# A change to a kernel

A Trainium2 kernel in raw Bass for eight cores. Each change is traced through the code before it is run; then its result is given, and at the end why.

## The inputs

From the reference program:

~~~python
kernel_name = 'mk_seq_postln_d1_jaxref_1024_d92851'
def setup_inputs(seed: int = 0):
    np.random.seed(seed)
    _w = jnp.asarray
    def _L0_attn_setup():
        import jax, jax.numpy as jnp
        import numpy as np
        import math
        D_MODEL = 1024
        N_HEADS = 16
        D_K = D_MODEL // N_HEADS
        MAX_REL = 32
        key = jax.random.key(seed)
        ks = jax.random.split(key, 8)
        B, S = (8, 1024)
        x = jax.random.normal(ks[0], (B, S, D_MODEL), dtype=jnp.float32)
        scale = 1.0 / math.sqrt(D_MODEL)
        Wq = jax.random.normal(ks[1], (D_MODEL, D_MODEL), dtype=jnp.float32) * scale
        Wk = jax.random.normal(ks[2], (D_MODEL, D_MODEL), dtype=jnp.float32) * scale
        Wv = jax.random.normal(ks[3], (D_MODEL, D_MODEL), dtype=jnp.float32) * scale
        Wo = jax.random.normal(ks[4], (D_MODEL, D_MODEL), dtype=jnp.float32) * scale
        b_o = jnp.zeros((D_MODEL,), dtype=jnp.float32)
        rel_k_emb = jax.random.normal(ks[5], (2 * MAX_REL + 1, D_K), dtype=jnp.float32) * 0.02
        rel_v_emb = jax.random.normal(ks[6], (2 * MAX_REL + 1, D_K), dtype=jnp.float32) * 0.02
        return {'x': x, 'Wq': Wq, 'Wk': Wk, 'Wv': Wv, 'Wo': Wo, 'b_o': b_o, 'rel_k_emb': rel_k_emb, 'rel_v_emb': rel_v_emb}
    _L0_attn_in = _L0_attn_setup()
    def _L0_ffn_setup():
        import jax, jax.numpy as jnp
        import numpy as np
        B, S, D_MODEL, D_HIDDEN = (4, 2048, 1024, 4096)
        def act_quant(x):
            scale = 127.0 / jnp.clip(jnp.max(jnp.abs(x), axis=-1, keepdims=True), 1e-05)
            return jnp.clip(jnp.round(x * scale), -128, 127) / scale
        def weight_quant(w):
            scale = 1.0 / jnp.clip(jnp.mean(jnp.abs(w)), 1e-05)
            return jnp.clip(jnp.round(w * scale), -1, 1) / scale
        def bit_linear(x, w):
            xq = x + jax.lax.stop_gradient(act_quant(x) - x)
            wq = w + jax.lax.stop_gradient(weight_quant(w) - w)
            return jnp.einsum('bsd,hd->bsh', xq, wq)
        def depthwise_conv1d(x_bcl, w, b):
            y = jax.lax.conv_general_dilated(x_bcl, w, window_strides=(1,), padding=[(1, 1)], dimension_numbers=('NCH', 'OIH', 'NCH'), feature_group_count=x_bcl.shape[1])
            return y + b[None, :, None]
        key = jax.random.key(seed)
        ks = jax.random.split(key, 5)
        lim1 = 1.0 / np.sqrt(D_MODEL)
        lim2 = 1.0 / np.sqrt(D_HIDDEN)
        limc = 1.0 / np.sqrt(3.0)
        return {'x': jax.random.normal(ks[0], (B, S, D_MODEL), dtype=jnp.float32), 'w1': jax.random.uniform(ks[1], (D_HIDDEN, D_MODEL), jnp.float32, -lim1, lim1), 'conv_w': jax.random.uniform(ks[2], (D_HIDDEN, 1, 3), jnp.float32, -limc, limc), 'conv_b': jax.random.uniform(ks[3], (D_HIDDEN,), jnp.float32, -limc, limc), 'w2': jax.random.uniform(ks[4], (D_MODEL, D_HIDDEN), jnp.float32, -lim2, lim2)}
    _L0_ffn_in = _L0_ffn_setup()
    _d = {
        "L0_attn_x": _L0_attn_in["x"],
        "L0_attn_Wq": _L0_attn_in["Wq"],
        "L0_attn_Wk": _L0_attn_in["Wk"],
        "L0_attn_Wv": _L0_attn_in["Wv"],
        "L0_attn_Wo": _L0_attn_in["Wo"],
        "L0_attn_b_o": _L0_attn_in["b_o"],
        "L0_attn_rel_k_emb": _L0_attn_in["rel_k_emb"],
        "L0_attn_rel_v_emb": _L0_attn_in["rel_v_emb"],
        "L0_ffn_w1": _L0_ffn_in["w1"],
        "L0_ffn_conv_w": _L0_ffn_in["conv_w"],
        "L0_ffn_conv_b": _L0_ffn_in["conv_b"],
        "L0_ffn_w2": _L0_ffn_in["w2"],
    }
    _x0 = _d["L0_attn_x"]
    _d["L0_attn_x"] = jax.random.normal(jax.random.fold_in(jax.random.key(seed), 1), (8, 2048, 1024), dtype=_x0.dtype)
    del _x0
    return _d
~~~

## The kernel

This version passes the check below. Parts that the changes do not touch are left out, as marked.

~~~python
import numpy as np
import concourse.bass as bass
import concourse.mybir as mybir
from contextlib import ExitStack
from concourse.bass_utils import run_bass_kernel_spmd
F32 = mybir.dt.float32
BF16 = mybir.dt.bfloat16
FP8 = mybir.dt.float8e4
AF = mybir.ActivationFunctionType
ALU = mybir.AluOpType
AX = mybir.AxisListType.X
RND_C = 1.5 * 2 ** 23
LOW = -3.0e38
S, D, H, DH = 2048, 1024, 16, 4096
NT, KC, HC = S // 128, D // 128, DH // 128
NPAIR = 32
# ... lines 17 to 19 left out
WIN = 192
CW = WIN + 96
CPAD = 8 * CW + 96
# ... lines 23 to 28 left out
class Prog:
# ... lines 30 to 47 left out
        self.w2_in = dt("w2_in", [DH, D], F32, kind="ExternalInput")
# ... lines 49 to 56 left out
    def _sbuf(self):
        nc = self.nc
        arena = nc.alloc_sbuf_tensor("arena", [128, SB_BYTES], mybir.dt.uint8)
        base = nc.lookup_mloc(arena).addr
        top = [base]
        def at(name, cols, dtype, alias=None, rows=128):
            n = (cols * mybir.dt.size(dtype) + 31) & ~31
            off = top[0] if alias is None else alias
            if alias is None:
                top[0] += n
            return nc.alloc_sbuf_tensor_at(name, [rows, cols], dtype, offset=off)
        o_kt, o_qt, o_vh, o_vl, o_a = (base + 32768 * i for i in range(5))
        o_w = o_a + 65536
        top[0] = o_w
        self.kt = at("kt", 8 * S, BF16, o_kt)
        self.qt = at("qt", 8 * S, BF16, o_qt)
# ... lines 73 to 78 left out
        K = 1024
        self.pt = at("pt", NPT * 1024, BF16, o_a)
        self.pw = at("pw", 8 * WIN, BF16, o_a + 12 * K)
        self.ut = at("ut", 2 * 1024, BF16, o_a + 15 * K)
        self.mrow = at("mrow", 2 * 512, BF16, o_a + 19 * K)
        self.mcol = at("mcol", 512, BF16, o_a + 21 * K)
        self.rec = at("rec", 512, F32, o_a + 22 * K)
# ... lines 86 to 92 stand in the diff
        self.bob = at("bob", D, F32, o_w)
        self.wo = at("wo", KC * D, BF16, o_a + 32 * K)
# ... lines 95 to 97 left out
        self.xq2 = at("xq2", HC * 512, BF16, o_qt)
        self.xqt = at("xqt", KC * S, BF16, o_vh)
        self.h2 = at("h2", HC * 512, F32, o_a)
# ... lines 101 to 110 stand in the diff
        self.rkt = at("rkt", 65, F32, o_qt + 640)
        self.rvd_st = at("rvd_st", 64, F32, o_qt + 928)
        self.ident = at("ident", 128, BF16)
        self.identf = at("identf", 128, F32)
        self.gk = at("gk", WIN, BF16)
# ... lines 116 to 122 stand in the diff
        self.epsc = at("epsc", 1, F32)
        self.n2s = at("n2s", 16, F32)
        self.wsum = at("wsum", 64, F32)
        self.sw = at("sw", 10, F32)
        self.st = at("st", 2 * 22, F32, nc.lookup_mloc(self.gk).addr)
# ... lines 128 to 130 left out
    def _psum(self):
# ... lines 132 to 134 left out
        self.psm = nc.alloc_psum_tensor("psm", [128, 512], F32)
# ... lines 136 to 139 left out
    def _count(self):
        self.ej, n = {}, 0
        for i in range(4):
            self.ej["F", 0, i] = n
            n += 1
# ... lines 145 to 156 stand in the diff
            if 1 <= a <= NPAIR and s == 2:
                self.ej["M", a - 1, 0] = n
# ... lines 159 to 162 left out
    def rbank(self, j):
        return self.bank(j % 3)
    def ebank(self, j):
        return self.bank(3 + j % 3)
    def window(self, t):
        return (32 if t == 0 else 0), (160 if t == NT - 1 else WIN)
# ... lines 169 to 193 left out
    def dve_consts(self, e):
# ... lines 195 to 202 left out
        e.memset(self.rvd[:, 64:128], 0.0)
        e.memset(self.sel[1][:, :], 1.0)
# ... lines 205 to 217 stand in the diff
        e.tensor_scalar(self.gk[:, 128:191], self.rkt[:, 1:64], self.rkt[:, 64:65], None, ALU.subtract)
        e.tensor_sub(self.dmix[96:128, :], self.rv64[96:128, :], self.rv0[96:128, :])
# ... lines 220 to 287 left out
    def act_proj(self, e):
        s = self.sem
        for i in range(0, ABS_AT, 2):
            e.wait_ge(s["proj_ps"], i + 1)
            e.activation(self.proj_dst(i), self.bank(i % 8), AF.Copy,
                         scale=1.0 if i < 32 else 0.125).then_inc(s["proj_act"], 1)
# ... lines 294 to 305 left out
    def load_w(self, e, i, sem):
# ... lines 307 to 310 left out
        else:
            hc = i - 32
            e.dma_start(out=o, in_=self.w2_in[hc * 128:(hc + 1) * 128, :]).then_inc(sem, 16)
    def dve_proj(self, e):
# ... lines 315 to 324 left out
        for i in range(64, 96):
            tt, hf = (i - 64) // 2, i % 2
# ... lines 327 to 335 left out
    def pe_rel(self, e, pr, i):
        s = self.sem
        j = self.ej["F", pr, i]
        if j >= 3:
            e.wait_ge(s["e_done"], j - 2)
        hs = slice(i // 2 * 64, i // 2 * 64 + 64)
        for k in range(2):
            q = self.q0(pr) + (i % 2 * 2 + k) * 128
# ... lines 344 to 405 stand in the diff
        j = self.ej["W", pr, i]
        hs = slice(hp * 64, hp * 64 + 64)
        e.wait_ge(s["e_done"], j - 2)
        for k in range(2):
# ... lines 410 to 427 stand in the diff
        m.then_inc(s["e_ps"], 1)
    def pe_av(self, e, pr, u):
        s = self.sem
        e.wait_ge(s["e_done"], self.ej["S", pr, u] + 2)
# ... lines 432 to 435 left out
        for kind, c0, c1 in self.kinds(pr // 8, u):
# ... lines 437 to 443 left out
        for hp in range(2):
# ... lines 445 to 449 left out
        for hp in range(2):
# ... lines 451 to 456 left out
    def pe_attention(self, e):
# ... lines 458 to 463 left out
        for i in range(4):
            self.pe_rel(e, 0, i)
# ... lines 466 to 479 stand in the diff
                j = self.ej["ws", 0, 0]
                e.wait_ge(s["e_done"], j - 2)
                e.wait_ge(s["w_sc"], 1)
                e.matmul(self.ebank(j)[:, 0:2], self.onesf[:, :], self.sw[:, 6:8],
                         start=True, stop=True).then_inc(s["e_ps"], 1)
# ... lines 485 to 491 left out
    def act_rel(self, e, pr, i):
        s = self.sem
        j = self.ej["F", pr, i]
        e.wait_ge(s["e_ps"], j + 1)
        if pr >= 2 and i == 0:
            e.wait_ge(s["f_out"], 32 * (pr - 1))
        o = ((pr % 2) * 8 + 2 * i) * WIN
        e.activation(self.fbuf[:, o:o + 2 * WIN], self.ebank(j)[:, 0:2 * WIN], AF.Copy).then_inc(s["e_done"], 1)
    def act_exp(self, e, pr, u, hp):
# ... lines 501 to 506 left out
        e.activation(self.pt[:, o:o + 512], self.ebank(j), AF.Exp).then_inc(s["e_done"], 1)
    def act_window(self, e, pr, i):
        s = self.sem
        j, hp = self.ej["W", pr, i], i // 2
# ... lines 511 to 520 stand in the diff
        e.wait_ge(s["e_ps"], j + 1)
        if pr >= 2:
            e.wait_ge(s["av"], pr - 1)
        o = pr % 2 * 512
        e.activation(self.mrow[:, o:o + 512], self.ebank(j), AF.Copy).then_inc(s["e_done"], 1)
# ... lines 526 to 531 left out
    def act_inv(self, e, pr):
        s = self.sem
        e.wait_ge(s["ln"], 2 * pr + 1)
        e.activation(self.rec[:, :], self.rec[:, :], AF.Exp, scale=-1.0).then_inc(s["ln"], 1)
    def act_attention(self, e):
        s = self.sem
        e.wait_ge(s["proj_dve"], 96 - ABS_AT // 2)
        for i in range(4):
            self.act_rel(e, 0, i)
# ... lines 541 to 546 stand in the diff
                self.act_ln(e, b - 1)
            if 0 <= b < NPAIR:
# ... lines 549 to 556 stand in the diff
                self.act_mrow(e, a - 1)
            if T == WS_AT + 2:
                j = self.ej["ws", 0, 0]
                e.wait_ge(s["e_ps"], j + 1)
                e.activation(self.sw[:, 8:10], self.ebank(j)[:, 0:2], AF.Copy).then_inc(s["e_done"], 1)
    def mxcol(self, pr, hp, tl, c):
        return ((pr % 2 * 2 + hp) * 4 + tl) * 6 + c
    def dve_max(self, e, T):
        s = self.sem
        pr, st = divmod(T, 16)
        tl, c = divmod(st, 4)
        g = pr // 8
        edge = 128 * (4 * g + tl) - 32
        for hp in range(2):
# ... lines 571 to 573 left out
            e.wait_ge(s["r_ps"], j + 1)
# ... lines 575 to 577 left out
            if k < 512:
                n = o + c + (2 if tl == 0 else 1) if k == 0 else o + g + 1
                r = e.reduce_max(self.mx[:, n:n + 1], b[:, k:512], axis=AX)
# ... lines 581 to 595 stand in the diff
        e.tensor_add(far, far, dl).then_inc(s["m"], 1)
        if pr:
            e.wait_ge(s["e_ps"], self.ej["M", pr - 1, 0] + 1)
        e.tensor_copy(col(2), dl.rearrange("p (h t) -> p h t", t=4)).then_inc(s["m"], 1)
# ... lines 600 to 609 stand in the diff
        e.wait_ge(s["ln"], 2 * pr + 2)
        q = self.q0(pr)
        e.tensor_mul(self.qt[:, q:q + 512], self.psc[:, :], self.rec[:, :]).then_inc(s["nrm"], 1)
    def dve_attention(self, e):
# ... lines 614 to 620 left out
        e.memset(self.pw[:, :], 0.0).then_inc(s["a_set"], 1)
        e.wait_ge(s["a_set"], 1)
        for T in range(NSTEP + 2):
            a, st = divmod(T, 16)
            b, u = divmod(T - LAG, 16)
# ... lines 626 to 636 stand in the diff
            if u == 1 and b >= 1:
# ... lines 638 to 643 left out
            if T == WS_AT:
                e.wait_ge(s["w_abs"], 64)
                e.reduce_sum(self.sw[:, 6:8], self.wsum[:, :].rearrange("p (a c) -> p a c", c=32),
                             axis=AX).then_inc(s["w_sc"], 1)
# ... lines 648 to 698 left out
        for hp in range(2):
# ... lines 700 to 726 left out
        for hp in range(2):
# ... lines 728 to 844 left out
    def act_norm1(self, e):
        s = self.sem
        for i in range(NT + 1):
# ... lines 848 to 854 left out
            if i >= 1:
# ... lines 856 to 859 left out
                e.activation(self.qtmp[:, (i - 1) % 2 * D: (i - 1) % 2 * D + D], self.xr[(i - 1) % 5][:, :], AF.Identity,
                             bias=self.rndc[:, :], scale=self.st1(i - 1, 19)).then_inc(s["qt1"], 1)
    def f1bank(self, f):
        return (self.pss[0][:, 0:512], self.pss[0][:, 512:1024], self.pss[1][:, 0:512])[f % 3]
    def f2bank(self, tl):
        return (self.pss[1][:, 512:1024], self.pss[2][:, 0:512], self.pss[2][:, 512:1024], self.psc[:, :])[tl]
# ... lines 866 to 872 left out
    def sp_ffn(self, e):
# ... lines 874 to 880 left out
        for b in range(4):
            for tl in range(4):
                r = b * 512 + tl * 128
                if b:
# ... lines 885 to 896 stand in the diff
            e.wait_ge(s["out%d" % tl], 64)
    def pe_f1(self, e, f):
        s = self.sem
        b, hc = f // HC, f % HC
        if f >= 3:
            e.wait_ge(s["cv"], 2 * (f - 2))
        for kc in range(KC):
            m = e.matmul(self.f1bank(f), self.w1q[:, kc * DH + hc * 128: kc * DH + hc * 128 + 128],
# ... lines 905 to 928 stand in the diff
            e.wait_ge(s["hl_pre"], 2)
        for tl in range(4):
# ... lines 931 to 960 stand in the diff
        s = self.sem
        b, hc = f // HC, f % HC
        e.wait_ge(s["f1"], f + 1)
        if b:
# ... lines 965 to 1034 stand in the diff
        k = 4 * b
        e.reduce_max(q2[:, 0:4], self.psm[:, :].rearrange("p (t c) -> p t c", c=128), axis=AX).then_inc(s["s2"], 1)
        e.wait_ge(s["s2"], k + 1)
        e.tensor_scalar(q2[:, 4:8], q2[:, 0:4], 1e-5, None, ALU.max).then_inc(s["s2"], 1)
        e.wait_ge(s["s2"], k + 2)
        e.reciprocal(q2[:, 8:12], q2[:, 4:8])
        e.tensor_scalar(self.a2[b % 2], q2[:, 4:8], self.sw[:, 5:6], None, ALU.mult).then_inc(s["s2"], 1)
        e.wait_ge(s["s2"], k + 3)
# ... lines 1043 to 1096 stand in the diff
        e.wait_ge(s["cwb_in"], 32)
        cwj = [bass.AP(self.cw, tap * HC, [[3 * HC, 128], [1, HC], [0, 3]]) for tap in (0, 2)]
        ps = self.psm[:, 0:HC * 6].rearrange("p (c t a) -> p c t a", t=3, a=2)
        hal = self.hal[:, :].rearrange("p (c t a) -> p c t a", t=3, a=2)
        for a in range(2):
            e.tensor_mul(hal[:, :, :, a], ps[:, :, :, a], cwj[a]).then_inc(s["hl_pre"], 1)
# ... lines 1103 to 1133 stand in the diff
        self.a2 = [self.q2[:, 12:16], self.q2[:, 16:20]]
        with ExitStack() as ctx:
# ... lines 1136 to 1174 left out
def kernel(L0_attn_x, L0_attn_Wq, L0_attn_Wk, L0_attn_Wv, L0_attn_Wo, L0_attn_b_o,
# ... lines 1176 to 1180 left out
    cw = np.asarray(L0_ffn_conv_w, f).reshape(HC, 128, 3)
# ... lines 1182 to 1202 left out
~~~

## The check

Each version is built for the chip and then run in the instruction-level simulator with its race detector on. The run must end, and the outputs must be finite and agree with the reference within bounds. A version can fail by a data race, a semaphore race, a deadlock, NaN or inf, wrong values, a read of memory that it has not written, or a refusal by the build. The simulator fills memory that was never written with NaN and refuses most reads of bytes that still belong to an earlier tile.

## Change 1, to the kernel above

~~~diff
--- before.py
+++ after.py
@@ -86,7 +86,7 @@
         self.fbuf = at("fbuf", 2 * 8 * WIN, BF16, o_a + 53 * K)
         self.cb = [at("cb%d" % i, CPAD, BF16, o_a + o * K) for i, o in enumerate((24, 59, 48))]
         self.mx = at("mx", 2 * 48, F32, o_a + 29 * K)
-        self.m8 = at("m8", 24, F32, o_a + 29 * K + 384)
+        self.m8 = at("m8", 32, F32, o_a + 29 * K + 384)
         self.onesf = at("onesf", 128, F32, o_a + 29 * K + 512)
         self.xr = [at("xr%d" % i, D, F32, o) for i, o in enumerate(
             (o_w + 4 * K, o_w + 8 * K, o_a, o_a + 4 * K, o_a + 8 * K))]
@@ -101,10 +101,13 @@
         self.w2s = at("w2s", 3 * 4096, FP8, o_vl)
         self.y = at("y", 4 * D, F32, o_vl + 12 * K)
         self.acc2 = at("acc2", 2 * 512, F32, o_vl + 28 * K)
+        self.habs = at("habs", 2048, F32, o_w + 4 * K)
         self.s2c = at("s2c", 4 * 128, F32, o_w)
         self.hal = at("hal", HC * 6, F32, o_w + 2048)
         self.cw = at("cw", 3 * HC, F32, o_w + 2816)
         self.cbi = at("cbi", HC, F32, o_w + 3200)
+        self.st2 = at("st2", 4 * 12, F32, o_w + 3328)
+        self.neg2 = at("neg2", 4, F32, o_w + 3520)
         self.wst = at("wst", 3 * 1024, F32)
         self.w16 = at("w16", 3 * 2048, BF16, o_w)
         self.zrow = at("zrow", 320, BF16, o_qt)
@@ -116,7 +119,6 @@
         self.rvd = at("rvd", 128, BF16)
         self.dmix = at("dmix", 64, BF16)
         self.sel = [at("sel%d" % i, 128, BF16) for i in range(3)]
-        self.selw = at("selw", WIN, BF16)
         self.onesb = at("onesb", 64, BF16)
         self.rv64 = at("rv64", 64, F32)
         self.rv0 = at("rv0", 64, F32)
@@ -145,12 +147,12 @@
         for T in range(NSTEP):
             a, s = divmod(T, 16)
             b, u = divmod(T - LAG, 16)
+            if a + 1 < NPAIR and s < 4:
+                self.ej["F", a + 1, s] = n
+                n += 1
             if 0 <= b < NPAIR:
                 self.ej["S", b, u] = n
                 n += 2
-            if a + 1 < NPAIR and s < 4:
-                self.ej["F", a + 1, s] = n
-                n += 1
             if 0 <= b < NPAIR and u < 4:
                 self.ej["W", b, u] = n
                 n += 1
@@ -205,13 +207,11 @@
         e.memset(self.sel[2][:, 0:96], 1.0)
         e.memset(self.sel[2][:, 96:128], 0.0)
         e.memset(self.dmix[:, :], 0.0)
-        e.memset(self.selw[:, :], 0.0)
         e.memset(self.sel[0][:, :], 0.0).then_inc(s["c_set"], 1)
         e.wait_ge(s["c_set"], 2)
         for r in (0, 64):
             e.memset(self.sel[2][r:r + 2, 96:128], 1.0)
             e.memset(self.sel[0][r:r + 2, :], 1.0)
-            e.memset(self.selw[r:r + 2, :], 1.0)
         e.wait_ge(s["c_in"], 16 * 5)
         e.tensor_scalar(self.gk[:, 0:128], bass.AP(self.rkt, 0, [[65, 128], [0, 128]]),
                         self.rkt[:, 64:65], None, ALU.subtract)
@@ -344,62 +344,76 @@
             m = e.matmul(self.ebank(j)[:, k * WIN:(k + 1) * WIN], self.qt[hs, q:q + 128], self.gk[hs, :],
                          start=(k == 0), stop=(k == 1))
         m.then_inc(s["e_ps"], 1)
-    def pe_first(self, e, T):
-        s = self.sem
+    def band_part(self, T):
         pr, st = divmod(T, 16)
         tl, c = divmod(st, 4)
         t = (pr // 8) * 4 + tl
         w0, w1 = self.window(t)
-        base = 128 * t - 32
-        a, b = max(base + w0, 512 * c), min(base + w1, 512 * c + 512)
-        if st == 0:
-            e.wait_ge(s["c_skew%d" % (pr % 3)], 32 * (pr // 3 + 1))
-        last = [None, None]
+        return max(128 * t - 32 + w0, 512 * c), min(128 * t - 32 + w1, 512 * c + 512)
+    def pe_first(self, e, T):
+        s = self.sem
+        pr, st = divmod(T, 16)
+        tl, c = divmod(st, 4)
+        t = (pr // 8) * 4 + tl
+        a, b = self.band_part(T)
         for hp in range(2):
             j = 2 * T + hp
             if j >= 3:
                 e.wait_ge(s["mx"], j - 2)
             hs = slice(hp * 64, hp * 64 + 64)
             p = (pr % 8) * S
-            last[hp] = e.matmul(self.rbank(j), self.qt[hs, p + t * 128: p + t * 128 + 128],
-                                self.kt[hs, p + c * 512: p + c * 512 + 512], start=True, stop=a >= b)
-        if a < b:
-            for hp in range(2):
-                cb = 96 + (hp * 4 + tl) * CW + a - base
-                last[hp] = e.matmul(self.rbank(2 * T + hp)[:, a - 512 * c: b - 512 * c], self.ident[:, :],
-                                    self.cb[pr % 3][:, cb: cb + b - a], start=False, stop=True)
+            m = e.matmul(self.rbank(j), self.qt[hs, p + t * 128: p + t * 128 + 128],
+                         self.kt[hs, p + c * 512: p + c * 512 + 512], start=True, stop=a >= b)
+            if a >= b:
+                m.then_inc(s["r_ps"], 1)
+    def pe_first_band(self, e, T):
+        s = self.sem
+        pr, st = divmod(T, 16)
+        tl, c = divmod(st, 4)
+        a, b = self.band_part(T)
+        if a >= b:
+            return
+        base = 128 * ((pr // 8) * 4 + tl) - 32
+        e.wait_ge(s["c_skew%d" % (pr % 3)], 32 * (pr // 3 + 1))
         for hp in range(2):
-            last[hp].then_inc(s["r_ps"], 1)
+            cb = 96 + (hp * 4 + tl) * CW + a - base
+            e.matmul(self.rbank(2 * T + hp)[:, a - 512 * c: b - 512 * c], self.ident[:, :],
+                     self.cb[pr % 3][:, cb: cb + b - a], start=False, stop=True).then_inc(s["r_ps"], 1)
+    def near(self, pr, u):
+        return [tl for tl in range(4) if abs(u - (pr // 8) * 4 - tl) <= 1]
     def pe_second(self, e, pr, u):
         s = self.sem
         g, p = pr // 8, (pr % 8) * S
         j = self.ej["S", pr, u]
         q = self.q0(pr)
-        last = [None, None]
+        near = self.near(pr, u)
         for hp in range(2):
             if j + hp >= 3:
                 e.wait_ge(s["e_done"], j + hp - 2)
             hs = slice(hp * 64, hp * 64 + 64)
             e.matmul(self.ebank(j + hp), self.kt[hs, p + u * 128: p + u * 128 + 128],
                      self.qt[hs, q:q + 512], start=True, stop=False)
-        for tl in range(4):
-            d = u - 4 * g - tl
-            if abs(d) > 1:
-                continue
-            for hp in range(2):
-                cb = (hp * 4 + tl) * CW + 128 * (d + 1)
-                e.matmul(self.ebank(j + hp)[:, tl * 128:tl * 128 + 128],
-                         self.cb[pr % 3][:, cb:cb + 128], self.ident[:, :], start=False, stop=False)
         if u == 0:
             e.wait_ge(s["e_done"], self.ej["M", pr, 0] + 1)
         for kind, c0, c1 in self.kinds(g, u):
             for hp in range(2):
                 r = slice(hp * 64, hp * 64 + 64)
                 o = pr % 2 * 512
-                last[hp] = e.matmul(self.ebank(j + hp)[:, c0:c1], self.sel[kind][r, :],
-                                    self.mrow[r, o + c0:o + c1], start=False, stop=(c1 == 512))
+                m = e.matmul(self.ebank(j + hp)[:, c0:c1], self.sel[kind][r, :],
+                             self.mrow[r, o + c0:o + c1], start=False, stop=(not near and c1 == 512))
+                if not near and c1 == 512:
+                    m.then_inc(s["e_ps"], 1)
+    def pe_second_band(self, e, pr, u):
+        s = self.sem
+        j = self.ej["S", pr, u]
+        near = self.near(pr, u)
         for hp in range(2):
-            last[hp].then_inc(s["e_ps"], 1)
+            for tl in near:
+                cb = (hp * 4 + tl) * CW + 128 * (u - (pr // 8) * 4 - tl + 1)
+                m = e.matmul(self.ebank(j + hp)[:, tl * 128:tl * 128 + 128],
+                             self.cb[pr % 3][:, cb:cb + 128], self.ident[:, :], start=False, stop=(tl == near[-1]))
+            if near:
+                m.then_inc(s["e_ps"], 1)
     def pe_window(self, e, pr, i):
         s = self.sem
         hp = i // 2
@@ -410,18 +424,28 @@
             tl = i % 2 * 2 + k
             t = (pr // 8) * 4 + tl
             w0, w1 = self.window(t)
-            o = self.ebank(j)[:, k * WIN + w0:k * WIN + w1]
             q, kb = self.q0(pr) + tl * 128, (pr % 8) * S + 128 * t - 32
-            cb, mr = 96 + (hp * 4 + tl) * CW, pr % 2 * 512 + tl * 128
-            e.matmul(o, self.qt[hs, q:q + 128], self.kt[hs, kb + w0:kb + w1], start=True, stop=False)
-            e.matmul(o, self.ident[:, :], self.cb[pr % 3][:, cb + w0:cb + w1], start=False, stop=False)
-            m = e.matmul(o, self.mrow[hs, mr:mr + 128], self.selw[hs, 0:w1 - w0], start=False, stop=True)
+            e.matmul(self.ebank(j)[:, k * WIN + w0:k * WIN + w1], self.qt[hs, q:q + 128],
+                     self.kt[hs, kb + w0:kb + w1], start=(k == 0), stop=False)
+    def pe_window_band(self, e, pr, i):
+        s = self.sem
+        j = self.ej["W", pr, i]
+        w = [self.window((pr // 8) * 4 + i % 2 * 2 + k) for k in range(2)]
+        if w[0] == w[1]:
+            m = e.matmul(self.ebank(j)[:, 0:2 * WIN].rearrange("p (a c) -> p a c", c=WIN), self.ident[:, :],
+                         bass.AP(self.cb[pr % 3], 96 + 2 * i * CW, [[CPAD, 128], [CW, 2], [1, WIN]]),
+                         start=False, stop=True)
+        else:
+            for k in range(2):
+                cb = 96 + (2 * i + k) * CW
+                m = e.matmul(self.ebank(j)[:, k * WIN + w[k][0]:k * WIN + w[k][1]], self.ident[:, :],
+                             self.cb[pr % 3][:, cb + w[k][0]:cb + w[k][1]], start=False, stop=(k == 1))
         m.then_inc(s["e_ps"], 1)
     def pe_mrow(self, e, pr):
         s = self.sem
         j = self.ej["M", pr, 0]
         e.wait_ge(s["e_done"], j - 2)
-        e.wait_ge(s["m"], 7 * (pr + 1))
+        e.wait_ge(s["m"], 8 * (pr + 1))
         for tl in range(4):
             m = e.matmul(self.ebank(j)[:, tl * 128:tl * 128 + 128], self.mcol[:, tl * 128:tl * 128 + 128],
                          self.ident[:, :], start=True, stop=True)
@@ -466,14 +490,20 @@
         for T in range(NSTEP + 1):
             a, st = divmod(T, 16)
             b, u = divmod(T - LAG, 16)
+            if a + 1 < NPAIR and st < 4:
+                self.pe_rel(e, a + 1, st)
             if 0 <= b < NPAIR:
                 self.pe_second(e, b, u)
             if a < NPAIR:
                 self.pe_first(e, T)
-            if a + 1 < NPAIR and st < 4:
-                self.pe_rel(e, a + 1, st)
             if 0 <= b < NPAIR and u < 4:
                 self.pe_window(e, b, u)
+            if 0 <= b < NPAIR:
+                self.pe_second_band(e, b, u)
+            if a < NPAIR:
+                self.pe_first_band(e, T)
+            if 0 <= b < NPAIR and u < 4:
+                self.pe_window_band(e, b, u)
             if 1 <= a <= NPAIR and st == 2:
                 self.pe_mrow(e, a - 1)
             if T == WS_AT + 2:
@@ -511,10 +541,12 @@
         e.wait_ge(s["e_ps"], j + 1)
         if i % 2 == 0:
             e.wait_ge(s["u_out%d" % hp], 16 * pr)
-        t = (pr // 8) * 4 + i % 2 * 2
-        c0, c1 = self.window(t)[0], WIN + self.window(t + 1)[1]
-        o = 2 * i * WIN
-        e.activation(self.pw[:, o + c0:o + c1], self.ebank(j)[:, c0:c1], AF.Exp).then_inc(s["e_done"], 1)
+        for k in range(2):
+            n = 2 * i + k
+            w0, w1 = self.window((pr // 8) * 4 + n % 4)
+            a = e.activation(self.pw[:, n * WIN + w0:n * WIN + w1], self.ebank(j)[:, k * WIN + w0:k * WIN + w1],
+                             AF.Exp, bias=self.m8[:, 24 + n:25 + n])
+        a.then_inc(s["e_done"], 1)
     def act_mrow(self, e, pr):
         s = self.sem
         j = self.ej["M", pr, 0]
@@ -541,6 +573,8 @@
         for T in range(NSTEP + 2):
             a, st = divmod(T, 16)
             b, u = divmod(T - LAG, 16)
+            if a + 1 < NPAIR and st < 4:
+                self.act_rel(e, a + 1, st)
             if 0 <= b < NPAIR:
                 self.act_exp(e, b, u, 0)
             if u == 1 and b >= 1:
@@ -549,8 +583,6 @@
                 self.act_exp(e, b, u, 1)
             if u == 1 and b >= 1:
                 self.act_inv(e, b - 1)
-            if a + 1 < NPAIR and st < 4:
-                self.act_rel(e, a + 1, st)
             if 0 <= b < NPAIR and u < 4:
                 self.act_window(e, b, u)
             if 1 <= a <= NPAIR and st == 2:
@@ -581,15 +613,15 @@
             r.then_inc(s["mx"], 1)
     def dve_rowmax(self, e, pr):
         s, g = self.sem, pr // 8
-        k = 7 * pr
-        far, near, m = (self.m8[:, 8 * i:8 * i + 8] for i in range(3))
+        k = 8 * pr
+        far, near, m, neg = (self.m8[:, 8 * i:8 * i + 8] for i in range(4))
         mx = self.mx[:, pr % 2 * 48:pr % 2 * 48 + 48].rearrange("p (t c) -> p t c", c=6)
         dl = bass.AP(self.cb[pr % 3], 96, [[CPAD, 128], [CW, 8]])
         def col(i):
             return bass.AP(self.mcol, i, [[512, 128], [64, 2], [128, 4]])
         e.wait_ge(s["mx"], 32 * (pr + 1))
         if pr:
-            e.wait_ge(s["m"], 7 * pr)
+            e.wait_ge(s["m"], 8 * pr)
         e.reduce_max(far, mx[:, :, 0:g + 1], axis=AX).then_inc(s["m"], 1)
         e.reduce_max(near, mx[:, :, g + 1:6], axis=AX).then_inc(s["m"], 1)
         e.wait_ge(s["m"], k + 1)
@@ -600,10 +632,12 @@
         e.wait_ge(s["m"], k + 3)
         e.tensor_max(m, far, near).then_inc(s["m"], 1)
         e.wait_ge(s["m"], k + 5)
+        if pr:
+            e.wait_ge(s["e_done"], self.ej["W", pr - 1, 3] + 1)
+        e.tensor_scalar(neg, m, -1.0, None, ALU.mult).then_inc(s["m"], 1)
         e.tensor_scalar(col(0), m.rearrange("p (h t) -> p h t", t=4), -1.0, None, ALU.mult).then_inc(s["m"], 1)
-        e.wait_ge(s["m"], k + 6)
-        e.scalar_tensor_tensor(col(1), m.rearrange("p (h t) -> p h t", t=4), -1.0, col(0), ALU.mult,
-                               ALU.subtract).then_inc(s["m"], 1)
+        e.wait_ge(s["m"], k + 7)
+        e.tensor_sub(col(1), neg.rearrange("p (h t) -> p h t", t=4), col(0)).then_inc(s["m"], 1)
     def dve_normalise(self, e, pr):
         s = self.sem
         e.wait_ge(s["av"], pr + 1)
@@ -626,11 +660,11 @@
             if a < NPAIR:
                 if st == 0 and a in (16, 24):
                     g = a // 8
-                    e.wait_ge(s["m"], 7 * a)
+                    e.wait_ge(s["m"], 8 * a)
                     e.memset(bass.AP(self.mx, g, [[96, 128], [48, 2], [24, 2]]), LOW).then_inc(s["mlow"], 1)
                     e.wait_ge(s["mlow"], g - 1)
                 if st == 0 and a >= 2:
-                    e.wait_ge(s["m"], 7 * (a - 1))
+                    e.wait_ge(s["m"], 8 * (a - 1))
                 self.dve_max(e, T)
                 if st == 15:
                     self.dve_rowmax(e, a)
@@ -885,12 +919,12 @@
                     e.wait_ge(s["out%d" % tl], 16 * b)
                 e.dma_start(out=self.y[:, tl * D:(tl + 1) * D],
                             in_=self.x1_d[r:r + 128, :]).then_inc(s["y_in%d" % tl], 16)
-            for q in range(8 * b + 3, 8 * b + 11):
+            for q in range(8 * b + 5 if b else 3, 8 * b + 13):
                 if q < 32:
                     self.sp_w2(e, q)
             for tl in range(4):
                 r = b * 512 + tl * 128
-                e.wait_ge(s["n2"], 13 * b + 10 + tl)
+                e.wait_ge(s["yn"], 4 * b + tl + 1)
                 e.dma_start(out=self.out_d[r:r + 128, :],
                             in_=self.y[:, tl * D:(tl + 1) * D]).then_inc(s["out%d" % tl], 16)
         for tl in range(4):
@@ -905,24 +939,39 @@
                          self.xqt[:, kc * S + b * 512: kc * S + b * 512 + 512],
                          start=(kc == 0), stop=(kc == KC - 1))
         m.then_inc(s["f1"], 1)
-    def pe_f2(self, e, b, j):
+    def pe_f2(self, e, b, j, c):
         s = self.sem
         q = 8 * b + j
-        e.wait_ge(s["w2_in%d" % (q % 3)], 16 * (q // 3 + 1))
+        if c == 0:
+            e.wait_ge(s["w2_in%d" % (q % 3)], 16 * (q // 3 + 1))
         if j < 4:
-            e.wait_ge(s["q"], HC * b + 8 * (j + 1))
-        if j % 4 == 0 and q:
-            e.wait_ge(s["ev"], 4 * (q // 4))
-        for i in range(8):
-            hc = j % 4 * 8 + i
+            e.wait_ge(s["q"], HC * b + 8 * j + 2 * c + 2)
+        last = b == 3 and j == 7 and c >= 2
+        if last:
+            if c == 3:
+                for tl in range(4):
+                    for i in range(4, 8):
+                        m = self.pe_f2_one(e, q, i, tl)
+                    m.then_inc(s["f2"], 1)
+            return
+        for i in range(2 * c, 2 * c + 2):
             for tl in range(4):
-                m = e.matmul(self.f2bank(tl), self.xq2[:, hc * 512 + tl * 128: hc * 512 + tl * 128 + 128],
-                             self.w2s[:, q % 3 * 4096 + i * 512: q % 3 * 4096 + i * 512 + 512],
-                             start=(hc == 0), stop=(hc == HC - 1))
-        m.then_inc(s["f2"], 1)
+                if q and j % 4 == 0 and i == 0:
+                    e.wait_ge(s["ev"], 4 * (q // 4 - 1) + tl + 1)
+                m = self.pe_f2_one(e, q, i, tl)
+        if c == 3:
+            m.then_inc(s["f2"], 1)
+    def pe_f2_one(self, e, q, i, tl):
+        hc = q % 4 * 8 + i
+        return e.matmul(self.f2bank(tl), self.xq2[:, hc * 512 + tl * 128: hc * 512 + tl * 128 + 128],
+                        self.w2s[:, q % 3 * 4096 + i * 512: q % 3 * 4096 + i * 512 + 512],
+                        start=(hc == 0), stop=(hc == HC - 1))
     def pe_scale2(self, e, b):
         s = self.sem
-        e.wait_ge(s["ab"], 15 * (b + 1))
+        n = b * HC + HC
+        if b < 3:
+            self.pe_f1(e, n)
+        e.wait_ge(s["ab"], 16 * (b + 1))
         if b:
             e.wait_ge(s["q"], HC * b)
         else:
@@ -931,30 +980,36 @@
             m = e.matmul(self.psm[:, tl * 128:(tl + 1) * 128], self.acc2[:, tl * 128:(tl + 1) * 128],
                          self.identf[:, :], start=True, stop=True, is_transpose=True)
         m.then_inc(s["am_T"], 1)
+        if b < 3:
+            self.pe_f1(e, n + 1)
         e.wait_ge(s["s2"], 4 * (b + 1))
         for tl in range(4):
             m = e.matmul(self.psm[:, tl * 128:(tl + 1) * 128], self.s2c[:, tl * 128:(tl + 1) * 128],
                          self.identf[:, :], start=True, stop=True)
         m.then_inc(s["s2_ps"], 1)
+        if b < 3:
+            self.pe_f1(e, n + 2)
     def pe_ffn(self, e):
         s = self.sem
         e.wait_ge(s["w1q_in"], 64)
         e.wait_ge(s["z"], NT)
-        for m in range(2):
-            e.wait_ge(s["xqt%d" % m], 16 * 8)
+        e.wait_ge(s["xqt0"], 16 * 7)
+        e.wait_ge(s["xqt1"], 16 * 6)
         for hc in range(HC):
             for kc in range(KC):
                 m = e.matmul(self.psm[:, hc * 6:hc * 6 + 6], self.w1q[:, kc * DH + hc * 128: kc * DH + hc * 128 + 128],
                              bass.AP(self.xqt, kc * S + 511, [[KC * S, 128], [512, 3], [1, 2]]),
                              start=(kc == 0), stop=(kc == KC - 1))
         m.then_inc(s["hal_ps"], 1)
+        for m in range(2):
+            e.wait_ge(s["xqt%d" % m], 16 * 8)
         for b in range(5):
             for j in range(8):
-                if b < 4:
-                    for c in range(4):
+                for c in range(4):
+                    if b < 4 and not (b and j == 0 and c < 3):
                         self.pe_f1(e, b * HC + 4 * j + c)
-                if b:
-                    self.pe_f2(e, b - 1, j)
+                    if b:
+                        self.pe_f2(e, b - 1, j, c)
             if b < 4:
                 self.pe_scale2(e, b)
     def act_ident(self, e, f):
@@ -965,70 +1020,100 @@
             e.wait_ge(s["q"], HC * (b - 1) + hc // 2 * 2 + 2)
         e.activation(self.h2[:, hc * 512:(hc + 1) * 512], self.f1bank(f), AF.Identity,
                      bias=self.cbi[:, hc:hc + 1], scale=self.cw[:, HC + hc:HC + hc + 1]).then_inc(s["id"], 1)
-    def act_silu(self, e, b, j):
-        s = self.sem
-        e.wait_ge(s["hl"], 8 * b + j + 1)
-        h = self.h2[:, j * 2048:(j + 1) * 2048]
+    def act_silu(self, e, b, v):
+        s = self.sem
+        e.wait_ge(s["hl"], 16 * b + v + 1)
+        h = self.h2[:, v * 1024:(v + 1) * 1024]
         e.activation(h, h, AF.Silu).then_inc(s["si"], 1)
+    def act_abs(self, e, b, v):
+        s = self.sem
+        e.wait_ge(s["si"], 16 * b + v + 1)
+        if v == 0:
+            if b:
+                e.wait_ge(s["am_T"], b)
+            o = self.acc2[:, :]
+        else:
+            if v >= 3:
+                e.wait_ge(s["ab"], 16 * b + v - 2)
+            elif b:
+                e.wait_ge(s["ab"], 16 * b)
+            o = self.habs[:, v % 2 * 1024:v % 2 * 1024 + 1024]
+        e.activation(o, self.h2[:, v * 1024:(v + 1) * 1024], AF.Abs).then_inc(s["sa"], 1)
     def act_ffn(self, e):
-        e.wait_ge(self.sem["cwb_in"], 32)
+        s = self.sem
+        e.wait_ge(s["cwb_in"], 32)
+        for m in range(2):
+            e.wait_ge(s["x1_out%d" % m], 16 * ((NT - m + 4) // 5))
         for b in range(4):
             for j in range(8):
-                for c in range(4):
-                    self.act_ident(e, b * HC + 4 * j + c)
+                f = b * HC + 4 * j
+                self.act_ident(e, f)
                 if j:
-                    self.act_silu(e, b, j - 1)
+                    self.act_silu(e, b, 2 * j - 1)
+                self.act_ident(e, f + 1)
+                if j:
+                    self.act_abs(e, b, 2 * j - 1)
                 if b >= 2 and j == 1:
                     self.act_sd2(e, b - 2)
-            self.act_silu(e, b, 7)
+                if b >= 2 and j == 2:
+                    for tl in range(4):
+                        self.act_norm2(e, b - 2, tl)
+                self.act_ident(e, f + 2)
+                self.act_ident(e, f + 3)
+                self.act_silu(e, b, 2 * j)
+                self.act_abs(e, b, 2 * j)
+            self.act_silu(e, b, 15)
+            self.act_abs(e, b, 15)
         for b in (2, 3):
             self.act_sd2(e, b)
+            for tl in range(4):
+                self.act_norm2(e, b, tl)
     def act_sd2(self, e, b):
         s = self.sem
-        e.wait_ge(s["n2"], 13 * b + 8)
+        e.wait_ge(s["n2"], 18 * b + 16)
         e.activation(self.n2s[:, 8:12], bass.AP(self.n2s, 1, [[16, 128], [2, 4]]), AF.Sqrt,
                      bias=self.epsc[:, :]).then_inc(s["sd2"], 1)
-    def dve_conv(self, e, b, j):
-        s = self.sem
-        for g in range(2):
-            for tap in (0, 2):
-                for c in range(2):
-                    hc = 4 * j + 2 * g + c
-                    f = b * HC + hc
-                    ps, h = self.f1bank(f), self.h2
-                    w = self.cw[:, tap * HC + hc: tap * HC + hc + 1]
-                    if tap == 0:
-                        e.wait_ge(s["id"], f + 1)
-                        o, i0 = h[:, hc * 512 + 1:hc * 512 + 512], ps[:, 0:511]
-                        e.scalar_tensor_tensor(o, i0, w, o, ALU.mult, ALU.add).then_inc(s["cv0"], 1)
-                    else:
-                        e.wait_ge(s["cv0"], f + 1)
-                        o, i0 = h[:, hc * 512:hc * 512 + 511], ps[:, 1:512]
-                        e.scalar_tensor_tensor(o, i0, w, o, ALU.mult, ALU.add).then_inc(s["cv"], 2)
-        e.wait_ge(s["cv"], 2 * (b * HC + 4 * j + 4))
-        h = self.h2[:, j * 2048:(j + 1) * 2048].rearrange("p (c t) -> p c t", t=512)
-        hal = self.hal[:, j * 24:(j + 1) * 24].rearrange("p (c t) -> p c t", t=6)
+    def act_norm2(self, e, b, tl):
+        s = self.sem
+        if tl == 0:
+            e.wait_ge(s["n2"], 18 * b + 18)
+        y = self.y[:, tl * D:(tl + 1) * D]
+        e.activation(y, y, AF.Identity, bias=self.neg2[:, tl:tl + 1],
+                     scale=self.n2s[:, 12 + tl:13 + tl]).then_inc(s["yn"], 1)
+    def dve_tap(self, e, b, hc, tap):
+        s = self.sem
+        f = b * HC + hc
+        ps, h = self.f1bank(f), self.h2
+        w = self.cw[:, tap * HC + hc: tap * HC + hc + 1]
+        if tap == 0:
+            e.wait_ge(s["id"], f + 1)
+            o, i0 = h[:, hc * 512 + 1:hc * 512 + 512], ps[:, 0:511]
+            e.scalar_tensor_tensor(o, i0, w, o, ALU.mult, ALU.add).then_inc(s["cv0"], 1)
+        else:
+            e.wait_ge(s["cv0"], f + 1)
+            o, i0 = h[:, hc * 512:hc * 512 + 511], ps[:, 1:512]
+            e.scalar_tensor_tensor(o, i0, w, o, ALU.mult, ALU.add).then_inc(s["cv"], 2)
+    def dve_halo(self, e, b, v):
+        s = self.sem
+        e.wait_ge(s["cv"], 2 * (b * HC + 2 * v + 2))
+        h = self.h2[:, v * 1024:(v + 1) * 1024].rearrange("p (c t) -> p c t", t=512)
+        hal = self.hal[:, v * 12:(v + 1) * 12].rearrange("p (c t) -> p c t", t=6)
         if b:
             i = e.tensor_add(h[:, :, 0:1], h[:, :, 0:1], hal[:, :, 2 * b - 2:2 * b - 1])
         if b < 3:
             i = e.tensor_add(h[:, :, 511:512], h[:, :, 511:512], hal[:, :, 2 * b + 1:2 * b + 2])
         i.then_inc(s["hl"], 1)
-    def dve_absmax(self, e, b, j):
-        s = self.sem
-        e.wait_ge(s["si"], 8 * b + j + 1)
-        h = self.h2[:, j * 2048:(j + 1) * 2048].rearrange("p (c t) -> p t c", t=512)
-        k = 15 * b + 2 * j - 1
-        if j == 0:
-            if b:
-                e.wait_ge(s["am_T"], b)
-            e.tensor_reduce(self.acc2[:, 0:512], h, axis=AX, op=ALU.max,
-                            apply_absolute_value=True).then_inc(s["ab"], 1)
-        else:
-            e.wait_ge(s["ab"], k)
-            e.tensor_reduce(self.acc2[:, 512:1024], h, axis=AX, op=ALU.max,
-                            apply_absolute_value=True).then_inc(s["ab"], 1)
-            e.wait_ge(s["ab"], k + 1)
-            e.tensor_max(self.acc2[:, 0:512], self.acc2[:, 0:512], self.acc2[:, 512:1024]).then_inc(s["ab"], 1)
+    def dve_absmax(self, e, b, v):
+        s = self.sem
+        a = self.acc2[:, :]
+        e.wait_ge(s["sa"], 16 * b + v + 1)
+        if v >= 2:
+            e.wait_ge(s["ab"], 16 * b + v - 1)
+        e.tensor_max(a, a, self.habs[:, v % 2 * 1024:v % 2 * 1024 + 1024]).then_inc(s["ab"], 1)
+    def dve_fold(self, e, b):
+        s = self.sem
+        e.wait_ge(s["ab"], 16 * b + 15)
+        e.tensor_max(self.acc2[:, 0:512], self.acc2[:, 0:512], self.acc2[:, 512:1024]).then_inc(s["ab"], 1)
     def dve_scale2(self, e, b):
         s, q2 = self.sem, self.q2
         e.wait_ge(s["am_T"], b + 1)
@@ -1043,54 +1128,53 @@
         e.tensor_scalar(self.s2c[:, :].rearrange("p (t c) -> p t c", c=128),
                         bass.AP(self.q2, 8, [[20, 128], [1, 4], [0, 128]]), 127.0, None,
                         ALU.mult).then_inc(s["s2"], 1)
-    def dve_quant2(self, e, b, j):
-        s = self.sem
-        if j == 0:
+    def dve_mul2(self, e, b, p):
+        s = self.sem
+        if p == 0:
             e.wait_ge(s["s2_ps"], b + 1)
-            if b:
-                e.wait_ge(s["f2"], 8 * b)
-        for st in range(2):
-            for i in range(4):
-                hc = 8 * j + 2 * i
-                h = self.h2[:, hc * 512:(hc + 2) * 512]
-                k = HC * b + hc
-                if st == 0:
-                    e.tensor_mul(h.rearrange("p (c t) -> p c t", t=512), h.rearrange("p (c t) -> p c t", t=512),
-                                 bass.AP(self.psm, 0, [[512, 128], [0, 2], [1, 512]])).then_inc(s["qm"], 2)
-                else:
-                    e.wait_ge(s["qm"], k + 2)
-                    e.tensor_scalar(self.xq2[:, hc * 512:(hc + 2) * 512], h, RND_C, RND_C, ALU.add,
-                                    ALU.subtract).then_inc(s["q"], 2)
-    def dve_out(self, e, b, hf):
-        s = self.sem
-        e.wait_ge(s["f2"], 8 * b + 4 * hf + 4)
+        h = self.h2[:, p * 1024:(p + 1) * 1024].rearrange("p (c t) -> p c t", t=512)
+        e.tensor_mul(h, h, bass.AP(self.psm, 0, [[512, 128], [0, 2], [1, 512]])).then_inc(s["qm"], 2)
+    def dve_rnd2(self, e, b, p):
+        s = self.sem
+        if p == 0 and b:
+            e.wait_ge(s["f2"], 8 * b)
+        e.wait_ge(s["qm"], HC * b + 2 * p + 2)
+        e.tensor_scalar(self.xq2[:, p * 1024:(p + 1) * 1024], self.h2[:, p * 1024:(p + 1) * 1024], RND_C, RND_C,
+                        ALU.add, ALU.subtract).then_inc(s["q"], 2)
+    def dve_out(self, e, b, hf, tl):
+        s = self.sem
+        e.wait_ge(s["f2"], 8 * b + 4 * hf + 4 + (tl if b == 3 and hf else 0))
+        if hf == 0:
+            e.wait_ge(s["y_in%d" % tl], 16 * (b + 1))
+        y = self.y[:, tl * D + hf * 512: tl * D + hf * 512 + 512]
+        e.scalar_tensor_tensor(y, self.f2bank(tl), self.a2[b % 2][:, tl:tl + 1], y, ALU.mult,
+                               ALU.add).then_inc(s["ev"], 1)
+    def dve_part2(self, e, b, hf, tl):
+        s = self.sem
+        e.wait_ge(s["ev"], 8 * b + 4 * hf + tl + 1)
+        if b and hf == 0 and tl == 0:
+            e.wait_ge(s["n2"], 18 * b)
+        o = tl * 12 + hf * 6
+        e.bn_stats(self.st2[:, o:o + 6], self.y[:, tl * D + hf * 512: tl * D + hf * 512 + 512]).then_inc(s["n2"], 1)
+    def dve_stats2(self, e, b):
+        s, n2 = self.sem, self.n2s
+        k = 18 * b + 4
         for tl in range(4):
-            if hf == 0:
-                e.wait_ge(s["y_in%d" % tl], 16 * (b + 1))
-            y = self.y[:, tl * D + hf * 512: tl * D + hf * 512 + 512]
-            e.scalar_tensor_tensor(y, self.f2bank(tl), self.a2[b % 2][:, tl:tl + 1], y, ALU.mult,
-                                   ALU.add).then_inc(s["ev"], 1)
-    def dve_stats2(self, e, b):
-        s, st, n2 = self.sem, self.st, self.n2s
-        e.wait_ge(s["ev"], 8 * b + 8)
+            self.dve_part2(e, b, 1, tl)
         for tl in range(4):
-            y = self.y[:, tl * D:(tl + 1) * D]
-            if tl:
-                e.wait_ge(s["n2"], 13 * b + 2 * tl)
-            e.bn_stats(st[:, 0:6], y[:, 0:512])
-            e.bn_stats(st[:, 6:12], y[:, 512:1024]).then_inc(s["n2"], 1)
-            e.wait_ge(s["n2"], 13 * b + 2 * tl + 1)
+            e.wait_ge(s["n2"], k + tl + 1)
+            if tl == 0 and b:
+                e.wait_ge(s["yn"], 4 * b)
             e.bn_aggr(n2[:, 2 * tl:2 * tl + 2],
-                      st[:, 0:12].rearrange("p (a c) -> p a c", c=6)).then_inc(s["n2"], 1)
-    def dve_norm2(self, e, b):
+                      self.st2[:, tl * 12:tl * 12 + 12].rearrange("p (a c) -> p a c", c=6)).then_inc(
+                          s["n2"], 2)
+    def dve_inv2(self, e, b):
         s, n2 = self.sem, self.n2s
         e.wait_ge(s["sd2"], b + 1)
         e.reciprocal(n2[:, 12:16], n2[:, 8:12]).then_inc(s["n2"], 1)
-        e.wait_ge(s["n2"], 13 * b + 9)
-        for tl in range(4):
-            y = self.y[:, tl * D:(tl + 1) * D]
-            e.tensor_scalar(y, y, n2[:, 2 * tl:2 * tl + 1], n2[:, 12 + tl:13 + tl], ALU.subtract,
-                            ALU.mult).then_inc(s["n2"], 1)
+        e.wait_ge(s["n2"], 18 * b + 17)
+        e.scalar_tensor_tensor(self.neg2[:, :], bass.AP(self.n2s, 0, [[16, 128], [2, 4]]), -1.0, n2[:, 12:16],
+                               ALU.mult, ALU.mult).then_inc(s["n2"], 1)
     def dve_ffn(self, e):
         s = self.sem
         e.wait_ge(s["hal_ps"], 1)
@@ -1103,31 +1187,74 @@
         e.wait_ge(s["hl_pre"], 2)
         for b in range(5):
             for j in range(8):
-                if b and j < 4:
-                    self.dve_quant2(e, b - 1, j)
+                t = 4 * j
+                conv, quant = b < 4, b >= 1 and j < 4
+                if quant:
+                    self.dve_mul2(e, b - 1, t)
+                    self.dve_mul2(e, b - 1, t + 1)
+                    self.dve_rnd2(e, b - 1, t)
+                if conv:
+                    self.dve_tap(e, b, t, 0)
+                if b and j == 4:
+                    for tl in range(4):
+                        self.dve_out(e, b - 1, 0, tl)
+                if quant:
+                    self.dve_rnd2(e, b - 1, t + 1)
+                if conv and j > 1:
+                    self.dve_absmax(e, b, 2 * j - 2)
+                if conv:
+                    self.dve_tap(e, b, t, 2)
+                if quant:
+                    self.dve_mul2(e, b - 1, t + 2)
+                if conv:
+                    self.dve_tap(e, b, t + 1, 0)
+                if quant:
+                    self.dve_rnd2(e, b - 1, t + 2)
+                if conv:
+                    self.dve_tap(e, b, t + 1, 2)
+                if quant:
+                    self.dve_mul2(e, b - 1, t + 3)
+                if conv:
+                    self.dve_halo(e, b, 2 * j)
                 if b >= 2 and j == 0:
-                    self.dve_out(e, b - 2, 1)
                     self.dve_stats2(e, b - 2)
-                if b >= 2 and j == 2:
-                    self.dve_norm2(e, b - 2)
-                if b and j == 4:
-                    self.dve_out(e, b - 1, 0)
-                if b < 4:
-                    self.dve_conv(e, b, j)
-                    if j:
-                        self.dve_absmax(e, b, j - 1)
+                if b >= 2 and j == 1:
+                    self.dve_inv2(e, b - 2)
+                if conv:
+                    self.dve_tap(e, b, t + 2, 0)
+                if quant:
+                    self.dve_rnd2(e, b - 1, t + 3)
+                if conv and j:
+                    self.dve_absmax(e, b, 2 * j - 1)
+                if conv:
+                    self.dve_tap(e, b, t + 2, 2)
+                    self.dve_tap(e, b, t + 3, 0)
+                if conv:
+                    self.dve_tap(e, b, t + 3, 2)
+                    self.dve_halo(e, b, 2 * j + 1)
+                if b and j == 6:
+                    for tl in range(4):
+                        self.dve_part2(e, b - 1, 0, tl)
             if b < 4:
-                self.dve_absmax(e, b, 7)
+                self.dve_absmax(e, b, 14)
+                if b:
+                    for tl in range(4):
+                        self.dve_out(e, b - 1, 1, tl)
+                self.dve_absmax(e, b, 15)
+                self.dve_fold(e, b)
                 self.dve_scale2(e, b)
-        self.dve_out(e, 3, 1)
-        self.dve_stats2(e, 3)
-        self.dve_norm2(e, 3)
+        for b in (2, 3):
+            if b == 3:
+                for tl in range(4):
+                    self.dve_out(e, b, 1, tl)
+            self.dve_stats2(e, b)
+            self.dve_inv2(e, b)
     SEMS = """c_in c_set c_ready c_ident z_out a_set wk_in wq_in wv_in wo_in x_in0 x_in1 x_in2 x_in3
         proj_ps proj_act proj_dve a_in0 a_in1 a_in2 w_abs w_sc w_in0 w_in1 w_in2 w_tern w_out0 w_out1 w_out2
         r_ps mx m mlow e_ps e_done f_out c_skew0 c_skew1 c_skew2 avs av ln nrm u_out0 u_out1 ut0 ut1
         bo_in xr_in0 xr_in1 xr_in2 xr_in3 xr_in4 xb o_ps z bn n1 xh qt1 xq1 sd1 sd2
         x1_out0 x1_out1 x1_out2 x1_out3 x1_out4 xqt0 xqt1 w1q_in
-        cwb_in hal_ps hl_pre f1 id cv0 cv hl si ab am_T s2 s2_ps qm q f2 ev n2
+        cwb_in hal_ps hl_pre f1 id cv0 cv hl si sa ab am_T s2 s2_ps qm q f2 ev n2 yn
         w2_in0 w2_in1 w2_in2 y_in0 y_in1 y_in2 y_in3 out0 out1 out2 out3""".split()
     def build(self):
         nc = self.nc
~~~

### Trace

Step 1, the hunks in order.
- `m8` grows from 24 to 32 F32 columns.
- `habs`, `st2` and `neg2` are new; `selw` goes.
- `ej` and the PE and ACT loops put F before S.
- `pe_first`, `pe_second` and `pe_window` each get a separate band part.
- `pe_window` loses its `selw` matmul; `act_window` takes a bias from `m8[:, 24+n]`.
- `dve_rowmax` goes from 7 to 8 increments of `m`.
- `sp_ffn` shifts its w2 loads and waits on `yn`.
- `pe_f2` is split by `c`; `pe_scale2` issues three `pe_f1`.
- FFN abs and the second norm move to ACT (`sa`, `yn`, `neg2`); `dve_ffn` is reinterleaved.
- `SEMS` gains `sa` and `yn`.

Step 2, space. `m8` runs from 29K+384 for 128 bytes to 29K+512, exactly where `onesf` starts. `cbi` ends at o_w+3328, `st2` (192 bytes) at 3520, `neg2` below 4096. `habs` is 8 KiB at o_w+4K, over `xr[0]` and `xr[1]`. ACT waits `x1_out0` at 16*4 (tiles 0, 5, 10, 15) and `x1_out1` at 16*3 (tiles 1, 6, 11), so those stores have read the bytes before `habs` is written.

Step 3, e-bank rotation. In a step with all jobs F=n, S=n+1 and n+2, W=n+3. `pe_window` waits `e_done` for j-2=n+1, so F's bank is drained. ACT runs `act_rel` first, and that needs only F's `e_ps`. Could PE stall waiting for S, whose band is issued later? The wait stops at F, so no. `e_ps` increments still come in the order F, S, S+1, W.

Step 4, window PSUM bits. `start=(k == 0)` clears the whole bank, so the k=1 matmul overwrites its own columns. The Trainium skill's PSUM page states that clearing rule. The joined band matmul is used only when both windows are equal, 384 columns with `cb` step `CW`; the other branch goes one k at a time. ACT reads only `w0:w1`. This is consistent.

Step 5, `neg`. Increments of `m`: far 1, near 2, add 3, copy 4, max 5, neg 6, col(0) 7, col(1) 8; `k + 7` covers neg and col(0). `n = 2*i+k` equals hp*4+tl, the order of `m8`. Is neg written before `act_window` reads it? `pe_mrow` waits `8 * (pr + 1)`, and W follows M through `e_done` and `e_ps`. Overwriting waits on `ej["W", pr - 1, 3] + 1`. That wait comes at DVE step 16pr+15, so a LAG of up to 28 is safe; LAG is not printed.

Step 6, r-banks. `r_ps` is raised once per hp, in `pe_first` if `a >= b`, else in the band. `c_skew` is waited before every `cb` read there. The next T reaches its bank waits only after these bands. That closes it.

Step 7, abs chain. For each b `ab` gets 15 from absmax v=1..15 and 1 from the fold, 16 in all, which `pe_scale2` expects. abs v=3 waits `ab >= 16b+1`, so absmax 1 has freed `habs` slot 1. DVE at j=2 runs absmax 2 and 3, at j=7 12 and 13, then 14 and 15. abs(2j-1) precedes `act_ident(f + 2)` and needs only the halo of j-1, so there is no cycle.

Step 8, f2 and ev. The last q=31 raises `f2` four times, to 35; `dve_out(3,1,tl)` waits 32+tl. `pe_f1` for f=n..n+2 is skipped at b≥1, j=0, c<3, so each f is issued once.

Step 9, `n2` counts. One batch gives 4 (part2 hf0), 4 (part2 hf1), 8 (aggr, 2 each), 2 (inv2), 18 in all. `act_sd2` waits 18b+16 and `act_norm2` 18b+18. Are these called once per batch? The loop `for b in range(5)` holds `if b >= 2 and j == 0: self.dve_stats2(e, b - 2)` and the matching `dve_inv2`, neither under `conv`. So b=2, 3 and 4 cover batches 0, 1 and 2. After the loop, `for b in (2, 3):` calls `dve_stats2` and `dve_inv2` for batch 2 again.

Step 10, following the end by hand. At b=4, j=0, `stats2(2)` brings `n2` to 52; ACT `sd2(2)` makes `sd2` 3; `inv2(2)` at j=1 brings `n2` to 54, and ACT normalises batch 2. At j=4 `dve_out(3,0)` waits `y_in` for batch 3, which overwrote `y`. At j=6 part2(3,0) makes `n2` 58. The extra `stats2(2)` finds all its waits already met (ev 21 to 24, yn 8). It runs bn_stats on batch 3's right half, still the raw x1, and brings `n2` to 62, then by aggr to 70.

Step 11, effect on ACT. `act_sd2(3)` waits 18*3+16=70, so it is released here, before `dve_out(3,1)`. It writes `n2s[:, 8:12]`. The extra `inv2(2)` waits `sd2 >= 3`, long met, and its `reciprocal(n2[:, 12:16], n2[:, 8:12])` reads the same columns. Does anything order them? ACT waits only for aggr and DVE only for the third sqrt, so nothing does. The extra inv2 then raises `n2` to 72, which meets `act_norm2(3, 0)`'s 18*3+18. ACT then rewrites `y` in place while DVE runs `dve_out(3,1,tl)` on the right halves and bn_stats on them. No wait orders those either: `dve_out` with hf=1 waits only `f2`. SP can also store `y` on `yn` meanwhile. The extra increments only make the `>=` waits pass early, so no hang follows.

Step 12, remaining places. `pe_ffn` waits `xqt0` at 16*7 and `xqt1` at 16*6 while an eighth DMA may be in flight. The Trainium skill warns about two DMAs sharing one semaphore; the issuing lines are left out, so this stays open. w2 load q=12 at b=0 waits on batch 1's early f2 at most, which does not need batch 0's stores; `sp_w2`'s waits are unseen.

Step 13, weighing. The repeated batch-2 statistics are certain from printed lines: ACT's sqrt against DVE's reciprocal on `n2s[:, 8:12]`, then ACT against DVE on `y`. Batch 3 would also come out wrong, but the unordered accesses are met first with the race detector on. The `xqt` threshold is only possible. The forecast is a data race.

Verdict before the run: it fails with a data race (chance of passing: 4 in 100).

### Result

The version failed with a data race.

~~~text
RaceCondition: Single-core race (core 0)
READ(st2_85) without proper synchronization with prior op WRITE(st2_85) which is DVE instruction #2517, but this READ is only synchronized with DVE instructions through #2516.
Prior Instruction I-25020 : DVE BNStats out=[dt.float32@st2_85_set:[[48, 128], [1, 6]]] in=[dt.float32@y_78_set:[[4096, 128], [1, 512]]]  update:S[s_n2]++1
Current Instruction I-25037 : DVE BNStatsAggregate out=[dt.float32@n2s_104_set:[[16, 128], [1, 2]]] in=[dt.float32@st2_85_set:[[48, 128], [1, 12]]]  update:S[s_n2]+=2
~~~

## Trying a fix

Steps 9 and 10 found it. After `part2(3,0)`, the repeated `stats2(2)` makes its first aggregate wait for 41 on `s_n2`, already passed, so DVE #2517's write of `st2_85` is uncovered. `for b in (2, 3):` in `dve_ffn` must finish batch 3 only.

~~~diff
--- before.py
+++ after.py
@@ -1244,10 +1244,8 @@
                 self.dve_fold(e, b)
                 self.dve_scale2(e, b)
-        for b in (2, 3):
-            if b == 3:
-                for tl in range(4):
-                    self.dve_out(e, b, 1, tl)
-            self.dve_stats2(e, b)
-            self.dve_inv2(e, b)
+        for tl in range(4):
+            self.dve_out(e, 3, 1, tl)
+        self.dve_stats2(e, 3)
+        self.dve_inv2(e, 3)
     SEMS = """c_in c_set c_ready c_ident z_out a_set wk_in wq_in wv_in wo_in x_in0 x_in1 x_in2 x_in3
         proj_ps proj_act proj_dve a_in0 a_in1 a_in2 w_abs w_sc w_in0 w_in1 w_in2 w_tern w_out0 w_out1 w_out2
~~~

Batch 3's first aggregate now waits for `n2` at 59, after the 58 earlier increments, so it covers the left-half statistics and its own right half. Aggregation ends at 70 and `inv2` at 72, matching both ACT waits. `ev` reaches 32 before the right-half statistics need it. The tail adds no work and leaves batch 2 finished in the main loop. A fault hidden in the final store or in unseen lines, or wrong values, remains possible but unlikely. Chance of passing: 90 in 100.

The patched version passed the check.

The run confirms that ending batch 2 in the main loop removes the reported race and that no second fault shows; the patched version was not run on a chip. The patch cures the fault: batch 3's aggregates now wait for counts that its own statistics raise. It gives up nothing of the change, since only a repeated call goes. The printed lines show no other place with the same slip.

## Why change 1 failed

The deciding rule, from the message and the Trainium skill's page "VectorE: DVE Perf Modes": a same-engine read after write with no explicit drain between needs a wait, and a wait for a count reached before the write supplies none.

Before the change, the code after the loop handled batch 3 alone, and each `bn_aggr` waited for the count raised by the `bn_stats` just before it.

The page says one intervening op removes the stale read, and seven stand between here. A chip is still harmed: the extra counts release ACT's batch 3 normalisation early, with wrong statistics.

The trace in hindsight. Steps 9 and 10 decided it: the repeated batch-2 call and its already met waits.

Step 13 put ACT's sqrt against DVE's reciprocal first; the reported pair is BNStats against BNStatsAggregate on `st2`, which step 10 passed over. Both come from the same repeated batch-2 pass of the loop `for b in (2, 3):`.

False: step 3, act_rel "needs only F's `e_ps`"; it also waits `f_out` when `pr >= 2 and i == 0`. Step 7, abs(2j-1) "needs only the halo of j-1"; for v >= 3 it also waits `ab` at 16b+v-2, met by DVE's absmax of step j-1.

Steps 5 and 12 rested on left-out lines (LAG, `xqt` issue, `sp_w2`). The patched version leaves the `xqt` thresholds as they are, and a simulator pass is no proof of them for a chip.

To carry over. When a loop's tail is rewritten with per-batch work hoisted into the main loop, list which batch each call handles and confirm each batch is handled once. A repeated call finds its cumulative semaphore thresholds already met, so its waits order nothing issued after those counts were reached.
